# A change to a kernel

A Trainium2 kernel in raw Bass. Each change is traced through the code before it is run; then its result is given, and at the end why.

## The inputs

The reference program's inputs, by name, type and shape:

~~~text
dense_ctx: float32 [512, 16]
ids: int32 [512, 32]
tbl_0: float32 [1000, 128]
tbl_1: float32 [1250, 128]
tbl_2: float32 [1250, 128]
tbl_3: float32 [125000, 128]
tbl_4: float32 [12500, 128]
tbl_5: float32 [1000, 128]
tbl_6: float32 [12500, 128]
tbl_7: float32 [12500, 128]
tbl_8: float32 [12500, 128]
tbl_9: float32 [12500, 128]
tbl_10: float32 [1250, 128]
tbl_11: float32 [1000, 128]
tbl_12: float32 [1000, 128]
tbl_13: float32 [1000, 128]
tbl_14: float32 [1250, 128]
tbl_15: float32 [12500, 128]
tbl_16: float32 [1250, 128]
tbl_17: float32 [1250, 128]
tbl_18: float32 [1250, 128]
tbl_19: float32 [12500, 128]
tbl_20: float32 [12500, 128]
tbl_21: float32 [1000, 128]
tbl_22: float32 [1000, 128]
tbl_23: float32 [1000, 128]
tbl_24: float32 [1250, 128]
tbl_25: float32 [1250, 128]
tbl_26: float32 [1000, 128]
tbl_27: float32 [1000, 128]
tbl_28: float32 [1000, 128]
tbl_29: float32 [1250, 128]
tbl_30: float32 [1250, 128]
tbl_31: float32 [1250, 128]
W_top1: float32 [512, 512]
b_top1: float32 [512]
W_top2: float32 [512, 256]
b_top2: float32 [256]
W_top3: float32 [256, 1]
~~~

## The kernel

This version passes the check below.

~~~python
import concourse.bass as bass
from concourse import mybir
from contextlib import ExitStack
P = 128
B, F, D = 512, 32, 128
ROWS = [1000, 1250, 1250, 125000, 12500, 1000, 12500, 12500, 12500, 12500, 1250, 1000, 1000, 1000,
        1250, 12500, 1250, 1250, 1250, 12500, 12500, 1000, 1000, 1000, 1250, 1250, 1000, 1000,
        1000, 1250, 1250, 1250]
PICK = 14
PICKED = sorted(range(F), key=lambda f: (ROWS[f], f))[:PICK]
GATHERED = [f for f in range(F) if f not in PICKED]
SLOTS = GATHERED + PICKED
GF = len(GATHERED)
KR = [-(-ROWS[f] // P) for f in PICKED]
KRMAX = max(KR)
CHUNK0 = [sum(KR[:t]) for t in range(PICK + 1)]
STEPS = sorted(set(KR))
PIECE = 2
PIECES0 = KR[0] // PIECE
LOW_CUT, HOT_CUT = [4, 4, 2], [3]
def cut(k, sizes):
    at = [0]
    while at[-1] < k:
        at.append(min(k, at[-1] + sizes[min(len(at), len(sizes)) - 1]))
    return list(zip(at[:-1], at[1:]))
LOWS = [cut(KR[0], [PIECE])] + [cut(k, LOW_CUT) for k in KR[1:]]
LOW0 = [sum(len(p) for p in LOWS[:t]) for t in range(PICK + 1)]
BY_ACT = [2, 2, 2, 2, 2, 2, 2, 2, 2, 2, 2, 3, 3, 3]
TWOS = -(-PICK // 2)
ACT0 = [sum(BY_ACT[:t]) for t in range(PICK + 1)]
ACT_K0 = [KR[0] - BY_ACT[0]] + [0] * (PICK - 1)
DVE_K0 = [0] + BY_ACT[1:]
GRP, BLK = 64, 128
GROUPS, BLOCKS = B // GRP, B // BLK
TB, SUB = 4, 32
MORE = GF - 4 * TB
BANKS = 1 + BLK // SUB
NB = BLOCKS * BANKS
TILES = [TB if k % BANKS else MORE for k in range(NB)]
TILE0 = [sum(TILES[:k]) for k in range(NB + 1)]
TURNED = PICK - 1
TABLES_HELD, IDS_HELD, HOT, AWAY, ROWS_HELD = 3, 4, 16, 8, 4
CTX = 16
PAIR_K = 16
PC = F * PAIR_K // P
H1, H2 = 512, 256
N1, N2 = H1 // P, H2 // P
PARTS = [(0, 2), (2, 3), (3, 4)]
def build(nc, row_ids, pick_ids, tables, picked, context, w1, w2, small, y):
    f32, f32r, i32, i16 = mybir.dt.float32, mybir.dt.float32r, mybir.dt.int32, mybir.dt.int16
    ALU = mybir.AluOpType
    ACT = mybir.ActivationFunctionType
    ctx = ExitStack()
    with ctx:
        def sb(name, shape, dt):
            return ctx.enter_context(nc.sbuf_tensor(name, shape, dt))
        def pb(name):
            return ctx.enter_context(nc.psum_tensor(name, [P, B], f32))
        def sem(name):
            return ctx.enter_context(nc.semaphore(name))
        ident = sb("ident", [P, P], f32)
        id_sb = sb("id_sb", [P, 2, TILE0[NB]], i32)
        row_no = sb("row_no", [P, TILE0[NB]], i32)
        rows = sb("rows", [P, ROWS_HELD, TB, D], f32)
        emb = sb("emb", [P, B, F], f32)
        own_row_i = sb("own_row_i", [P, len(STEPS), KRMAX], i32)
        less_row = sb("less_row", [P, len(STEPS), KRMAX], f32)
        pick_id = sb("pick_id", [P, IDS_HELD, B], i16)
        home = sb("home", [P, 2, 2 * F, BLK // 4], f32)
        table = home[:, :, :, :].rearrange("p i c g -> p (i c g)")[:, 0:TABLES_HELD * KRMAX * D].rearrange(
            "p (t n) -> p t n", t=TABLES_HELD)
        high = sb("high", [P, TABLES_HELD, KRMAX * D], f32r)
        low = sb("low", [P, TABLES_HELD, KRMAX * D], f32r)
        onehot = sb("onehot", [P, HOT, B], f32r)
        away = sb("away", [P, AWAY, B], mybir.dt.float16)
        dot_sb = home
        pairs = sb("pairs", [P, BLOCKS, 4, PC, BLK // 4], f32)
        w1_sb = sb("w1_sb", [P, PC, H1], f32)
        w2_sb = sb("w2_sb", [P, N1, H2], f32)
        small_sb = sb("small_sb", [P, N1 + 2 * N2], f32)
        h1 = sb("h1", [P, N1, B], f32)
        h2 = sb("h2", [P, N2, B], f32)
        y_row = sb("y_row", [1, B], f32)
        b1 = small_sb[:, 0:N1]
        b2 = small_sb[:, N1:N1 + N2]
        w3 = small_sb[:, N1 + N2:N1 + 2 * N2]
        turn_ps = [pb(f"turn_ps{i}") for i in range(2)]
        free_ps = [pb(f"free_ps{i}") for i in range(2)]
        two_ps = [ctx.enter_context(nc.psum_tensor(f"two_ps{i}", [P, 2, B], f32)) for i in range(2)]
        pick_ps = [two_ps[(TWOS - 1) % 2][:, i, :] for i in range(2)]
        dot_ps = [free_ps, [two_ps[TWOS % 2][:, i, :] for i in range(2)]]
        own_ps = dot_ps[0][0][:, 0:len(STEPS) * KRMAX].rearrange("p (i k) -> p i k", k=KRMAX)
        h1_ps = [[pick_ps[r % 2][:, BLK * n:BLK * (n + 1)] for n in range(N1)] for r in range(BLOCKS - 1)]
        h1_ps += [[bank[:, 0:BLK] for bank in (turn_ps[0], turn_ps[1], dot_ps[0][1], dot_ps[1][0])]]
        h2_ps = [[dot_ps[0][0][:, 2 * BLK * n:2 * BLK * (n + 1)] for n in range(N2)],
                 [pick_ps[1][:, BLK * n:BLK * (n + 1)] for n in range(N2)],
                 [bank[:, 0:BLK] for bank in (dot_ps[1][1], dot_ps[0][0])]]
        y_ps = [pick_ps[0][0:1, 0:2 * BLK], pick_ps[0][0:1, 2 * BLK:3 * BLK], pick_ps[1][0:1, 0:BLK]]
        last_dot_ps = [dot_ps[1][1], dot_ps[0][1]]
        LAST = BLOCKS - 1
        dot_out = [nc.dram_tensor(f"dot_out{r}", (4, F * (F + 1), BLK // 4), f32).ap() for r in range(BLOCKS)]
        row_ids_in = sem("row_ids_in")
        pick_ids_in = [sem(f"pick_ids_in{t}") for t in range(PICK)]
        piece_in = [sem(f"piece_in{j}") for j in range(PIECES0)]
        table_in = [sem(f"table_in{t}") for t in range(PICK)]
        context_in = sem("context_in")
        weights_in = sem("weights_in")
        rows_in = [sem(f"rows_in{i}") for i in range(ROWS_HELD)]
        stored = sem("stored")
        ident_ready = sem("ident_ready")
        own_rows_made = sem("own_rows_made")
        own_row_ready = sem("own_row_ready")
        less_row_ready = sem("less_row_ready")
        row_no_ready = sem("row_no_ready")
        high_ready = sem("high_ready")
        low_ready = sem("low_ready")
        onehot_dve = sem("onehot_dve")
        away_ready = sem("away_ready")
        onehot_act = sem("onehot_act")
        picked_done = sem("picked_done")
        pick_emb_ready = sem("pick_emb_ready")
        turned = sem("turned")
        emb_ready = sem("emb_ready")
        last_emb_dve = sem("last_emb_dve")
        dots = sem("dots")
        dots_act = sem("dots_act")
        dots_dve = sem("dots_dve")
        dots_stored = [sem(f"dots_stored{r}") for r in range(BLOCKS)]
        pairs_in = [sem(f"pairs_in{r}") for r in range(BLOCKS)]
        h1_done = sem("h1_done")
        h1_act = sem("h1_act")
        h1_dve = sem("h1_dve")
        h2_done = sem("h2_done")
        h2_act = sem("h2_act")
        h2_dve = sem("h2_dve")
        y_done = sem("y_done")
        y_copied = sem("y_copied")
        def width(t):
            return KR[t] * D
        def by_dve(t):
            return CHUNK0[t] - ACT0[t]
        def samples(part):
            r0, r1 = PARTS[part]
            return slice(BLK * r0, BLK * r1)
        def copy_dots(copy, grp, j):
            at = GRP // 4 * (grp % 2) + GRP // 8 * j
            return copy(dot_sb[:, grp // 2 % 2, :, at:at + GRP // 8],
                        dot_ps[grp % 2][j][:, :].rearrange("p (g c) -> p c g", c=2 * F))
        def dots_store(queue, r, s):
            queue.dma_start(dot_out[r][s, 0:F * F, :].rearrange("(a j) g -> a j g", j=F),
                            dot_sb[32 * s:32 * s + 32, r % 2, F * (s % 2):F * (s % 2) + F, :]
                            ).then_inc(dots_stored[r], 16)
        def pairs_load(queue, r, q):
            skewed = dot_out[r].rearrange("s (a x) g -> a s x g", x=F + 1)
            queue.dma_start(pairs[32 * q:32 * q + 32, r, :, :, :].rearrange("a s c g -> a s (c g)"),
                            skewed[:, :, 1 + PC * q:1 + PC * (q + 1), :].rearrange("a s c g -> a s (c g)")
                            ).then_inc(pairs_in[r], 16)
        def copy_last_emb(copy, half):
            out = emb[:, B - SUB:B, 8 * half:8 * half + 8].rearrange("p b (i f) -> p i b f", i=TB // 2)
            return copy(out, turn_ps[(NB - 1 + half) % 2][:, 0:2 * P].rearrange("p (i b f) -> p i b f", i=TB // 2, f=4))
        def copy_last_dots(copy, half):
            at = BLK // 4 - GRP // 8 + GRP // 16 * half
            return copy(dot_sb[:, LAST % 2, :, at:at + GRP // 16],
                        last_dot_ps[half][:, 0:B // 2].rearrange("p (g c) -> p c g", c=2 * F))
        block = ctx.enter_context(nc.Block())
        @block.sync
        def _(sp):
            def ids_load(t):
                if t >= IDS_HELD:
                    sp.wait_ge(onehot_dve, by_dve(t - IDS_HELD + 1))
                    sp.wait_ge(away_ready, ACT0[t - IDS_HELD + 1])
                sp.dma_start(pick_id[:, t % IDS_HELD, :], pick_ids[:, t, :]).then_inc(pick_ids_in[t], 16)
            def table_load(t):
                if t >= TABLES_HELD:
                    sp.wait_ge(low_ready, LOW0[t - TABLES_HELD + 1])
                sp.dma_start(table[:, t % TABLES_HELD, 0:width(t)],
                             picked[P * CHUNK0[t]:P * CHUNK0[t + 1], :].rearrange("(p k) d -> p (k d)", k=KR[t])
                             ).then_inc(table_in[t], 16)
            sp.dma_start(id_sb[:, :, :], row_ids).then_inc(row_ids_in, 16)
            first = picked[0:P * KR[0], :].rearrange("(p k) d -> p (k d)", k=KR[0])
            n = PIECE * D
            for j in range(PIECES0):
                sp.dma_start(table[:, 0, n * j:n * (j + 1)], first[:, n * j:n * (j + 1)]).then_inc(piece_in[j], 16)
            table_load(1)
            for t in range(2, PICK):
                ids_load(t)
                table_load(t)
            for r in range(BLOCKS):
                sp.dma_start(dot_out[r][:, F * F:F * F + CTX, :], context[r]).then_inc(context_in, 16)
            sp.dma_start(small_sb[:, :], small).then_inc(weights_in, 16)
            for c in (0, 2):
                sp.dma_start(w1_sb[:, c:c + 2, :], w1[:, c:c + 2, :]).then_inc(weights_in, 16)
            sp.dma_start(w2_sb[:, :, :], w2.rearrange("(c p) n -> p c n", p=P)).then_inc(weights_in, 16)
            sp.wait_ge(context_in, 16 * BLOCKS)
            def block_out(r):
                sp.wait_ge(dots_act, 2 * r + 2 + (r == LAST))
                sp.wait_ge(dots_dve, 2 * r + 2)
                for s in mine(r):
                    dots_store(sp, r, s)
            def block_in(r):
                sp.wait_ge(dots_stored[r], 64)
                for q in mine(r):
                    pairs_load(sp, r, q)
            def mine(r):
                return range(4 if r == 2 else 2)
            block_out(0)
            block_in(0)
            block_out(1)
            block_in(1)
            block_out(2)
            block_in(2)
            block_out(LAST)
            block_in(LAST)
            sp.wait_ge(y_copied, 2)
            sp.dma_start(y.rearrange("b o -> o b"), y_row[:, :]).then_inc(stored, 16)
            sp.wait_ge(stored, 16)
        @block.gpsimd
        def _(pool):
            for i, k in enumerate(STEPS):
                pool.iota(own_row_i[:, i, 0:k], [[1, k]], base=0, channel_multiplier=k).then_inc(own_rows_made, 1)
            pool.memset(ident[:, :], 0.0).then_inc(ident_ready, 1)
            pool.wait_ge(ident_ready, 1)
            pool.affine_select(out=ident[:, :], in_=ident[:, :], compare_op=ALU.not_equal, fill=1.0,
                               base=0, pattern=[[-1, P]], channel_multiplier=1).then_inc(ident_ready, 1)
            pool.wait_ge(row_no_ready, 1)
            for k in range(NB):
                if k >= ROWS_HELD:
                    pool.wait_ge(turned, k - ROWS_HELD + 1)
                for i in range(TILES[k]):
                    c = TILE0[k] + i
                    pool.indirect_dma_start(
                        rows[:, k % ROWS_HELD, i, :], None, tables,
                        bass.IndirectOffsetOnAxis(ap=row_no[:, c:c + 1], axis=0)
                    ).then_inc(rows_in[k % ROWS_HELD], 16)
        @block.vector
        def _(dve):
            def split_low(t, a, b):
                at = t % TABLES_HELD
                dve.tensor_tensor(low[:, at, a:b], table[:, at, a:b], high[:, at, a:b],
                                  ALU.subtract).then_inc(low_ready, 1)
            def make_onehots(t, k0, k1):
                i, k = STEPS.index(KR[t]), k0
                while k < k1:
                    c = CHUNK0[t] + k
                    n = min(k1 - k, HOT - c % HOT)
                    if c + n > HOT:
                        dve.wait_ge(picked_done, c + n - HOT)
                    ids = pick_id[:, t % IDS_HELD, :].unsqueeze(1).broadcast_to([P, n, B])
                    own = own_ps[:, i, k:k + n].unsqueeze(2).broadcast_to([P, n, B])
                    dve.tensor_tensor(onehot[:, c % HOT:c % HOT + n, :], ids, own, ALU.is_equal).then_inc(onehot_dve, n)
                    k += n
            def relu(out, sums, bias, n):
                return dve.tensor_scalar(out, sums, bias[:, n:n + 1], 0.0, ALU.add, ALU.max)
            def dots_out(grp):
                dve.wait_ge(dots, 2 * grp + 2)
                if grp >= 4:
                    dve.wait_ge(dots_stored[grp // 2 - 2], 64)
                copy_dots(dve.tensor_copy, grp, 1).then_inc(dots_dve, 1)
            dve.wait_ge(own_rows_made, len(STEPS))
            for i, k in enumerate(STEPS):
                dve.tensor_copy(own_ps[:, i, 0:k], own_row_i[:, i, 0:k]).then_inc(own_row_ready, 1)
            dve.wait_ge(row_ids_in, 16)
            dve.tensor_tensor(row_no[:, :], id_sb[:, 0, :], id_sb[:, 1, :].bitcast(f32), ALU.add).then_inc(row_no_ready, 1)
            dve.wait_ge(own_row_ready, len(STEPS))
            for i, k in enumerate(STEPS):
                dve.tensor_scalar(less_row[:, i, 0:k], own_ps[:, i, 0:k], -1.0, None, ALU.mult).then_inc(less_row_ready, 1)
            dve.wait_ge(pick_ids_in[0], 16)
            for j in range(PIECES0):
                make_onehots(0, PIECE * j, min(PIECE * (j + 1), KR[0] - BY_ACT[0]))
                dve.wait_ge(high_ready, j + 1)
                split_low(0, PIECE * D * j, PIECE * D * (j + 1))
            for t in range(1, PICK):
                dve.wait_ge(high_ready, PIECES0 + t)
                if t >= TABLES_HELD:
                    dve.wait_ge(picked_done, CHUNK0[t - TABLES_HELD + 1])
                dve.wait_ge(pick_ids_in[t], 16)
                hots = cut(KR[t] - BY_ACT[t], HOT_CUT)
                for i in range(max(len(hots), len(LOWS[t]))):
                    if i < len(LOWS[t]):
                        split_low(t, D * LOWS[t][i][0], D * LOWS[t][i][1])
                    if i < len(hots):
                        make_onehots(t, DVE_K0[t] + hots[i][0], DVE_K0[t] + hots[i][1])
            def relu1(r):
                dve.wait_ge(h1_done, r + 1)
                for n in range(N1):
                    last = relu(h1[:, n, BLK * r:BLK * (r + 1)], h1_ps[r][n], b1, n)
                last.then_inc(h1_dve, 1)
            for grp in range(GROUPS - 2):
                dots_out(grp)
            relu1(0)
            relu1(1)
            dots_out(GROUPS - 2)
            dve.wait_ge(turned, NB)
            copy_last_emb(dve.tensor_copy, 1).then_inc(last_emb_dve, 1)
            dve.wait_ge(dots, 2 * GROUPS)
            copy_last_dots(dve.tensor_copy, 0).then_inc(dots_dve, 1)
            relu1(2)
            for part in (0, 1):
                dve.wait_ge(h2_done, part + 1)
                for n in range(N2):
                    last = relu(h2[:, n, samples(part)], h2_ps[part][n], b2, n)
                last.then_inc(h2_dve, 1)
            for n in (1, 3):
                dve.wait_ge(h1_done, BLOCKS + n)
                relu(h1[:, n, samples(2)], h1_ps[LAST][n], b1, n).then_inc(h1_dve, 1)
            dve.wait_ge(h2_done, 4)
            relu(h2[:, 1, samples(2)], h2_ps[2][1], b2, 1).then_inc(h2_dve, 1)
        @block.scalar
        def _(act):
            def copy(out, in_):
                return act.activation(out, in_, ACT.Copy)
            def relu(out, sums, bias, n):
                return act.activation(out, sums, ACT.Relu, bias=bias[:, n:n + 1])
            def split_high(t):
                act.wait_ge(table_in[t], 16)
                if t >= TABLES_HELD:
                    act.wait_ge(picked_done, CHUNK0[t - TABLES_HELD + 1])
                at = t % TABLES_HELD
                copy(high[:, at, 0:width(t)], table[:, at, 0:width(t)]).then_inc(high_ready, 1)
            def make_away(t):
                i = STEPS.index(KR[t])
                act.wait_ge(pick_ids_in[t], 16)
                for n in range(BY_ACT[t]):
                    m, k = ACT0[t] + n, ACT_K0[t] + n
                    if m >= AWAY:
                        act.wait_ge(onehot_act, m - AWAY + 1)
                    act.activation(away[:, m % AWAY, :], pick_id[:, t % IDS_HELD, :], ACT.Abs,
                                   bias=less_row[:, i, k:k + 1]).then_inc(away_ready, 1)
            def make_onehots(t):
                for m in range(ACT0[t], ACT0[t + 1]):
                    c = CHUNK0[t] + ACT_K0[t] - ACT0[t] + m
                    act.wait_ge(away_ready, m + 1)
                    if c >= HOT:
                        act.wait_ge(picked_done, c - HOT + 1)
                    act.activation(onehot[:, c % HOT, :], away[:, m % AWAY, :], ACT.Relu, bias=1.0, scale=-1.0
                                   ).then_inc(onehot_act, 1)
            def pick_out(two):
                t0, t1 = 2 * two, min(2 * two + 2, PICK)
                act.wait_ge(picked_done, CHUNK0[t1])
                copy(emb[:, :, GF + t0:GF + t1],
                     two_ps[two % 2][:, 0:t1 - t0, :].rearrange("p t b -> p b t")).then_inc(pick_emb_ready, 1)
            def emb_out(k):
                act.wait_ge(turned, k + 1)
                r, u = divmod(k, BANKS)
                if u == 0:
                    out = emb[:, BLK * r:BLK * (r + 1), 4 * TB:GF]
                    in_ = turn_ps[k % 2][:, 0:MORE * P].rearrange("p (f b) -> p b f", f=MORE)
                else:
                    b0 = BLK * r + SUB * (u - 1)
                    out = emb[:, b0:b0 + SUB, 0:4 * TB].rearrange("p b (i f) -> p i b f", i=TB)
                    in_ = turn_ps[k % 2][:, :].rearrange("p (i b f) -> p i b f", i=TB, f=4)
                copy(out, in_).then_inc(emb_ready, 1)
            def dots_out(grp):
                act.wait_ge(dots, 2 * grp + 1)
                if grp >= 4:
                    act.wait_ge(dots_stored[grp // 2 - 2], 64)
                copy_dots(copy, grp, 0).then_inc(dots_act, 1)
            for t in range(2):
                act.dma_start(pick_id[:, t, :], pick_ids[:, t, :]).then_inc(pick_ids_in[t], 16)
            for j in range(PIECES0):
                act.wait_ge(piece_in[j], 16)
                n = PIECE * D
                copy(high[:, 0, n * j:n * (j + 1)], table[:, 0, n * j:n * (j + 1)]).then_inc(high_ready, 1)
            act.wait_ge(less_row_ready, len(STEPS))
            make_away(0)
            make_onehots(0)
            make_away(1)
            split_high(1)
            make_onehots(1)
            make_away(2)
            split_high(2)
            for t in range(PICK):
                if t + 2 < PICK:
                    make_onehots(t + 2)
                if t % 2 or t == PICK - 1:
                    pick_out(t // 2)
                if t:
                    emb_out(t - 1)
                if t + 3 < PICK:
                    make_away(t + 3)
                    split_high(t + 3)
            def half_out(r):
                act.wait_ge(dots_act, 2 * r + 2)
                act.wait_ge(dots_dve, 2 * r + 2)
                for s in (2, 3):
                    dots_store(act, r, s)
            def half_in(r):
                act.wait_ge(dots_stored[r], 64)
                for q in (2, 3):
                    pairs_load(act, r, q)
            dots_out(0)
            dots_out(1)
            half_out(0)
            emb_out(TURNED)
            dots_out(2)
            dots_out(3)
            half_in(0)
            for k in range(TURNED + 1, NB - 5):
                emb_out(k)
            half_out(1)
            dots_out(4)
            dots_out(5)
            emb_out(NB - 5)
            emb_out(NB - 4)
            half_in(1)
            dots_out(6)
            emb_out(NB - 3)
            emb_out(NB - 2)
            dots_out(7)
            act.wait_ge(turned, NB)
            copy_last_emb(copy, 0).then_inc(emb_ready, 1)
            act.wait_ge(dots, 2 * GROUPS)
            copy_last_dots(copy, 1).then_inc(dots_act, 1)
            act.wait_ge(dots_dve, GROUPS)
            act.wait_ge(dots_act, GROUPS + 1)
            for s in (2, 3):
                dots_store(act, LAST, s)
            act.wait_ge(dots_stored[LAST], 64)
            for q in (2, 3):
                pairs_load(act, LAST, q)
            for n in (0, 2):
                act.wait_ge(h1_done, BLOCKS + n)
                relu(h1[:, n, samples(2)], h1_ps[LAST][n], b1, n).then_inc(h1_act, 1)
            act.wait_ge(y_done, 1)
            copy(y_row[:, 0:3 * BLK].rearrange("p (r g s) -> p r s g", r=3, s=4),
                 pick_ps[0][0:1, 0:3 * BLK].rearrange("p (r s g) -> p r s g", r=3, s=4)).then_inc(y_copied, 1)
            act.wait_ge(h2_done, 3)
            relu(h2[:, 0, samples(2)], h2_ps[2][0], b2, 0).then_inc(h2_act, 1)
            act.wait_ge(y_done, 2)
            copy(y_row[:, 3 * BLK:B].rearrange("p (g s) -> p s g", s=4),
                 y_ps[2].rearrange("p (s g) -> p s g", s=4)).then_inc(y_copied, 1)
        @block.tensor
        def _(pe):
            def pick(t):
                if t >= 4:
                    pe.wait_ge(pick_emb_ready, t // 2 - 1)
                at, out = t % TABLES_HELD, two_ps[t // 2 % 2][:, t % 2, :]
                for k in range(KR[t]):
                    c = CHUNK0[t] + k
                    for i, (first, _) in enumerate(LOWS[t]):
                        if k == first:
                            pe.wait_ge(low_ready, LOW0[t] + i + 1)
                    if 0 <= k - ACT_K0[t] < BY_ACT[t]:
                        pe.wait_ge(onehot_act, ACT0[t] + k - ACT_K0[t] + 1)
                    else:
                        pe.wait_ge(onehot_dve, by_dve(t) + k - DVE_K0[t] + 1)
                    pe.matmul(out, high[:, at, D * k:D * (k + 1)], onehot[:, c % HOT, :],
                              start=(k == 0), stop=False)
                    pe.matmul(out, low[:, at, D * k:D * (k + 1)], onehot[:, c % HOT, :],
                              start=False, stop=(k == KR[t] - 1)).then_inc(picked_done, 1)
            def turn(k):
                pe.wait_ge(rows_in[k % ROWS_HELD], 16 * sum(TILES[k % ROWS_HELD:k + 1:ROWS_HELD]))
                if k >= 2:
                    pe.wait_ge(emb_ready, k - 1)
                if k == NB - 1:
                    pe.wait_ge(emb_ready, k)
                for i in range(TILES[k]):
                    bank, at = k % 2, i
                    if k == NB - 1:
                        bank, at = (k + i // 2) % 2, i % 2
                    last = pe.transpose(turn_ps[bank][:, at * P:(at + 1) * P], rows[:, k % ROWS_HELD, i, :], ident[:, :])
                last.then_inc(turned, 1)
            def dot(grp, j):
                r, half = divmod(2 * grp + j, BANKS - 1)
                pe.wait_ge(emb_ready, BANKS * r + half + 2)
                if grp >= 2:
                    if j == 0:
                        pe.wait_ge(dots_act, grp - 1)
                    else:
                        pe.wait_ge(dots_dve, grp - 1)
                final = grp == GROUPS - 1 and j == 1
                if final:
                    pe.wait_ge(last_emb_dve, 1)
                    pe.wait_ge(dots_dve, grp)
                for i in range(GRP // 4):
                    g, h = divmod(i, 2)
                    b = GRP * grp + GRP // 2 * j + 2 * i
                    e = emb[:, b:b + 2, :].rearrange("p b f -> p (b f)")
                    bank = dot_ps[grp % 2][j]
                    if final:
                        bank, g = last_dot_ps[g // 4], g % 4
                    out = bank[64 * h:64 * h + 64, 64 * g:64 * g + 64]
                    last = pe.matmul(out, e, e, start=True, stop=True, tile_position=(0, 64 * h))
                last.then_inc(dots, 1)
            def dot_group(grp):
                dot(grp, 0)
                dot(grp, 1)
            def sum1(r, n):
                for c in range(PC):
                    last = pe.matmul(h1_ps[r][n], w1_sb[:, c, n * P:(n + 1) * P], pairs[:, r:r + 1, :, c, :],
                                     start=(c == 0), stop=(c == PC - 1))
                return last
            def layer1(r):
                pe.wait_ge(pairs_in[r], 64)
                for n in range(N1):
                    last = sum1(r, n)
                last.then_inc(h1_done, 1)
            def sum2(part, n, c):
                return pe.matmul(h2_ps[part][n], w2_sb[:, c, n * P:(n + 1) * P], h1[:, c, samples(part)],
                                 start=(c == 0), stop=(c == N1 - 1))
            def sum3(part):
                for c in range(N2):
                    last = pe.matmul(y_ps[part], w3[:, c:c + 1], h2[:, c, samples(part)],
                                     start=(c == 0), stop=(c == N2 - 1))
                return last
            pe.wait_ge(ident_ready, 2)
            for t in range(PICK):
                pick(t)
                if t:
                    turn(t - 1)
            pe.wait_ge(pick_emb_ready, TWOS)
            dot_group(0)
            dot_group(1)
            turn(TURNED)
            dot_group(2)
            dot_group(3)
            for k in range(TURNED + 1, NB - 5):
                turn(k)
            dot_group(4)
            dot_group(5)
            turn(NB - 5)
            turn(NB - 4)
            dot(6, 0)
            pe.wait_ge(weights_in, 64)
            layer1(0)
            layer1(1)
            turn(NB - 3)
            turn(NB - 2)
            dot(6, 1)
            dot(7, 0)
            pe.wait_ge(pairs_in[2], 64)
            pe.wait_ge(h1_dve, 1)
            sum1(2, 0)
            turn(NB - 1)
            sum1(2, 1)
            dot(7, 1)
            sum1(2, 2)
            sum1(2, 3).then_inc(h1_done, 1)
            pe.wait_ge(h1_dve, 2)
            pe.wait_ge(dots_act, GROUPS - 1)
            for n in range(N2):
                for c in range(N1):
                    last = sum2(0, n, c)
            last.then_inc(h2_done, 1)
            pe.wait_ge(h1_dve, 3)
            for n in range(N2):
                for c in range(N1):
                    last = sum2(1, n, c)
            last.then_inc(h2_done, 1)
            pe.wait_ge(pairs_in[LAST], 64)
            pe.wait_ge(emb_ready, NB)
            pe.wait_ge(dots_dve, GROUPS)
            pe.wait_ge(dots_act, GROUPS + 1)
            for n in range(N1):
                sum1(LAST, n).then_inc(h1_done, 1)
            pe.wait_ge(h2_dve, 2)
            sum3(0)
            sum3(1).then_inc(y_done, 1)
            for c in range(N1):
                if c % 2:
                    pe.wait_ge(h1_dve, BLOCKS + c // 2)
                else:
                    pe.wait_ge(h1_act, 1 + c // 2)
                for n in range(N2):
                    last = sum2(2, n, c)
                    if c == N1 - 1:
                        last.then_inc(h2_done, 1)
            pe.wait_ge(h2_act, 1)
            pe.wait_ge(h2_dve, 3)
            sum3(2).then_inc(y_done, 1)
def layout(inputs):
    import numpy as np
    ids = np.asarray(inputs["ids"])
    tbl = [np.asarray(inputs[f"tbl_{f}"]) for f in range(F)]
    start = np.cumsum([0] + [ROWS[f] for f in GATHERED])[:GF].astype(np.float32)
    def by_gather(a):
        tiles = []
        for r in range(BLOCKS):
            of = a[BLK * r:BLK * (r + 1)]
            tiles += [of[:, f] for f in range(4 * TB, GF)]
            tiles += [of[SUB * u:SUB * (u + 1), 4 * i:4 * i + 4].reshape(P) for u in range(BLK // SUB) for i in range(TB)]
        return np.stack(tiles, axis=1)
    starts = by_gather(np.broadcast_to(start, (B, GF)))
    row_ids = np.stack([by_gather(ids[:, GATHERED]), starts.view(ids.dtype)], axis=1)
    order = np.arange(B).reshape(BLOCKS, BLK // 4, 4).transpose(0, 2, 1).reshape(B)
    context = np.asarray(inputs["dense_ctx"])[order].T.reshape(CTX, BLOCKS, 4, BLK // 4).transpose(1, 2, 0, 3)
    w_top1 = np.asarray(inputs["W_top1"])
    place = np.zeros((F, F), np.int64)
    iu, ju = np.triu_indices(F, k=1)
    place[iu, ju] = place[ju, iu] = np.arange(len(iu))
    w1 = np.zeros((F, PAIR_K, H1), w_top1.dtype)
    for a in range(F - 1):
        for k in range(PAIR_K):
            i, j = divmod((F + 1) * a + k + 1, F)
            w1[a, k] = w_top1[place[SLOTS[i], SLOTS[j]]]
    w1[F - 1] = w_top1[len(iu):]
    small = np.concatenate([np.asarray(inputs["b_top1"]).reshape(N1, P).T,
                            np.asarray(inputs["b_top2"]).reshape(N2, P).T,
                            np.asarray(inputs["W_top3"]).reshape(N2, P).T], axis=1)
    return {
        "row_ids": np.ascontiguousarray(row_ids),
        "pick_ids": np.ascontiguousarray(np.broadcast_to(
            np.ascontiguousarray(ids[:, PICKED].T).view(np.int16)[:, ::2], (P, PICK, B))),
        "tables": np.concatenate([tbl[f] for f in GATHERED]),
        "picked": np.concatenate([np.pad(tbl[f], ((0, P * k - ROWS[f]), (0, 0))) for f, k in zip(PICKED, KR)]),
        "context": np.ascontiguousarray(context),
        "w1": np.ascontiguousarray(w1.reshape(F, 4, PC, H1).transpose(1, 0, 2, 3).reshape(P, PC, H1)),
        "w2": np.asarray(inputs["W_top2"]),
        "small": np.ascontiguousarray(small),
    }
def kernel(**inputs):
    import concourse.bacc as bacc
    from concourse.bass_utils import run_bass_kernel_spmd
    nc = bacc.Bacc("TRN2", target_bir_lowering=False, num_devices=1)
    arrays = layout(inputs)
    aps = [nc.dram_tensor(n, a.shape, mybir.dt.from_np(a.dtype), kind="ExternalInput").ap()
           for n, a in arrays.items()]
    y = nc.dram_tensor("y", (B, 1), mybir.dt.float32, kind="ExternalOutput").ap()
    build(nc, *aps, y)
    return run_bass_kernel_spmd(nc, [arrays], core_ids=[0]).results[0]["y"]
~~~

## The check

Each version is built for the chip and then run in the instruction-level simulator with its race detector on. The run must end, and the outputs must be finite and agree with the reference within bounds. A version can fail by a data race, a semaphore race, a deadlock, NaN or inf, wrong values, a read of memory that it has not written, or a refusal by the build. The simulator fills memory that was never written with NaN and refuses most reads of bytes that still belong to an earlier tile. The race detector takes semaphore waits and drains, with what follows from them, as order. Queue order serves between TensorE's matmuls and transposes, except in the row-tile case below; on another engine it does not order a compute instruction's write after an earlier compute instruction's read, whatever the distance. It also counts as data races, when nothing orders them, two engines on one PSUM bank and 32-partition quadrant, reads included; two matmuls from different row tiles of one tiling mode into one bank and quadrant; and two Pool instructions in which different Q7 cores both read or both write the same 16 partitions, the cores being counted from each operand's start partition. A wait on an engine's compute instruction covers its earlier compute instructions. Most reads of SBUF or PSUM bytes last written under another tensor's name are refused, padding included.

## Change 1, to the kernel above

~~~diff
--- before.py
+++ after.py
@@ -39,6 +39,7 @@
 TILES = [TB if k % BANKS else MORE for k in range(NB)]
 TILE0 = [sum(TILES[:k]) for k in range(NB + 1)]
 TURNED = PICK - 1
+WARM = 8
 TABLES_HELD, IDS_HELD, HOT, AWAY, ROWS_HELD = 3, 4, 16, 8, 4
 CTX = 16
 PAIR_K = 16
@@ -120,6 +121,7 @@
         picked_done = sem("picked_done")
         pick_emb_ready = sem("pick_emb_ready")
         turned = sem("turned")
+        last_pick_dve = sem("last_pick_dve")
         emb_ready = sem("emb_ready")
         last_emb_dve = sem("last_emb_dve")
         dots = sem("dots")
@@ -285,6 +287,9 @@
                 for n in range(N1):
                     last = relu(h1[:, n, BLK * r:BLK * (r + 1)], h1_ps[r][n], b1, n)
                 last.then_inc(h1_dve, 1)
+            dve.wait_ge(picked_done, CHUNK0[PICK])
+            dve.tensor_copy(emb[:, BLK:B, GF + PICK - 1], two_ps[(PICK - 1) // 2 % 2][:, (PICK - 1) % 2, BLK:B]
+                            ).then_inc(last_pick_dve, 1)
             for grp in range(GROUPS - 2):
                 dots_out(grp)
             relu1(0)
@@ -327,18 +332,24 @@
                     act.activation(away[:, m % AWAY, :], pick_id[:, t % IDS_HELD, :], ACT.Abs,
                                    bias=less_row[:, i, k:k + 1]).then_inc(away_ready, 1)
             def make_onehots(t):
-                for m in range(ACT0[t], ACT0[t + 1]):
+                m = ACT0[t]
+                while m < ACT0[t + 1]:
                     c = CHUNK0[t] + ACT_K0[t] - ACT0[t] + m
-                    act.wait_ge(away_ready, m + 1)
-                    if c >= HOT:
-                        act.wait_ge(picked_done, c - HOT + 1)
-                    act.activation(onehot[:, c % HOT, :], away[:, m % AWAY, :], ACT.Relu, bias=1.0, scale=-1.0
-                                   ).then_inc(onehot_act, 1)
+                    n = min(ACT0[t + 1] - m, HOT - c % HOT, AWAY - m % AWAY)
+                    act.wait_ge(away_ready, m + n)
+                    if c + n > HOT:
+                        act.wait_ge(picked_done, c + n - HOT)
+                    act.activation(onehot[:, c % HOT:c % HOT + n, :], away[:, m % AWAY:m % AWAY + n, :], ACT.Relu,
+                                   bias=1.0, scale=-1.0).then_inc(onehot_act, n)
+                    m += n
             def pick_out(two):
                 t0, t1 = 2 * two, min(2 * two + 2, PICK)
                 act.wait_ge(picked_done, CHUNK0[t1])
                 copy(emb[:, :, GF + t0:GF + t1],
                      two_ps[two % 2][:, 0:t1 - t0, :].rearrange("p t b -> p b t")).then_inc(pick_emb_ready, 1)
+            def pick_one_out(t, b0, b1):
+                act.wait_ge(picked_done, CHUNK0[t + 1])
+                copy(emb[:, b0:b1, GF + t], two_ps[t // 2 % 2][:, t % 2, b0:b1]).then_inc(pick_emb_ready, 1)
             def emb_out(k):
                 act.wait_ge(turned, k + 1)
                 r, u = divmod(k, BANKS)
@@ -372,7 +383,9 @@
             for t in range(PICK):
                 if t + 2 < PICK:
                     make_onehots(t + 2)
-                if t % 2 or t == PICK - 1:
+                if t >= PICK - 2:
+                    pick_one_out(t, 0, B if t < PICK - 1 else BLK)
+                elif t % 2:
                     pick_out(t // 2)
                 if t:
                     emb_out(t - 1)
@@ -421,11 +434,11 @@
             for n in (0, 2):
                 act.wait_ge(h1_done, BLOCKS + n)
                 relu(h1[:, n, samples(2)], h1_ps[LAST][n], b1, n).then_inc(h1_act, 1)
+            act.wait_ge(h2_done, 3)
+            relu(h2[:, 0, samples(2)], h2_ps[2][0], b2, 0).then_inc(h2_act, 1)
             act.wait_ge(y_done, 1)
             copy(y_row[:, 0:3 * BLK].rearrange("p (r g s) -> p r s g", r=3, s=4),
                  pick_ps[0][0:1, 0:3 * BLK].rearrange("p (r s g) -> p r s g", r=3, s=4)).then_inc(y_copied, 1)
-            act.wait_ge(h2_done, 3)
-            relu(h2[:, 0, samples(2)], h2_ps[2][0], b2, 0).then_inc(h2_act, 1)
             act.wait_ge(y_done, 2)
             copy(y_row[:, 3 * BLK:B].rearrange("p (g s) -> p s g", s=4),
                  y_ps[2].rearrange("p (s g) -> p s g", s=4)).then_inc(y_copied, 1)
@@ -504,13 +517,16 @@
                                      start=(c == 0), stop=(c == N2 - 1))
                 return last
             pe.wait_ge(ident_ready, 2)
+            for _ in range(WARM):
+                pe.matmul(two_ps[1][:, 0, 0:P], ident[:, :], ident[:, :], start=True, stop=True)
             for t in range(PICK):
                 pick(t)
                 if t:
                     turn(t - 1)
-            pe.wait_ge(pick_emb_ready, TWOS)
+            pe.wait_ge(pick_emb_ready, TWOS + 1)
             dot_group(0)
             dot_group(1)
+            pe.wait_ge(last_pick_dve, 1)
             turn(TURNED)
             dot_group(2)
             dot_group(3)
@@ -547,15 +563,14 @@
                 for c in range(N1):
                     last = sum2(1, n, c)
             last.then_inc(h2_done, 1)
+            pe.wait_ge(h2_dve, 1)
+            sum3(0)
             pe.wait_ge(pairs_in[LAST], 64)
             pe.wait_ge(emb_ready, NB)
             pe.wait_ge(dots_dve, GROUPS)
             pe.wait_ge(dots_act, GROUPS + 1)
             for n in range(N1):
                 sum1(LAST, n).then_inc(h1_done, 1)
-            pe.wait_ge(h2_dve, 2)
-            sum3(0)
-            sum3(1).then_inc(y_done, 1)
             for c in range(N1):
                 if c % 2:
                     pe.wait_ge(h1_dve, BLOCKS + c // 2)
@@ -565,6 +580,8 @@
                     last = sum2(2, n, c)
                     if c == N1 - 1:
                         last.then_inc(h2_done, 1)
+            pe.wait_ge(h2_dve, 2)
+            sum3(1).then_inc(y_done, 1)
             pe.wait_ge(h2_act, 1)
             pe.wait_ge(h2_dve, 3)
             sum3(2).then_inc(y_done, 1)
~~~

### Trace

1. Hunks in order.
- `WARM = 8`: a constant.
- New semaphore `last_pick_dve`.
- DVE: after `picked_done >= CHUNK0[PICK]`, copies `two_ps[0][:, 1, 128:512]` into `emb[:, 128:512, 31]` and increments `last_pick_dve`.
- ACT `make_onehots`: batches n slots of `away` and `onehot` per Relu; waits and increments scale with n.
- New `pick_one_out`: copies one bank of `two_ps` into one `emb` column and increments `pick_emb_ready`.
- ACT loop: t = 12 and t = 13 use `pick_one_out`, with widths B and BLK.
- ACT tail: the `h2` relu moves before the first `y_row` copy.
- PE: 8 warm matmuls into `two_ps[1][:, 0, 0:128]`; `pick_emb_ready` target becomes `TWOS + 1`; new wait on `last_pick_dve` before `turn(TURNED)`.
- PE tail: `sum3(0)` moves earlier, behind `h2_dve >= 1`; `sum3(1)` moves later, behind `h2_dve >= 2`.

2. Constants. ROWS holds ten entries of 1000 (indices 0, 5, 11, 12, 13, 21, 22, 23, 26, 27, and also 28), which on recount is eleven. So PICKED is eleven tables with KR = 8 and three with KR = 10, matching the three 3s in BY_ACT. CHUNK0[11] = 88, CHUNK0[12] = 98, CHUNK0[13] = 108, CHUNK0[14] = 118. GF = 18, TWOS = 7. `pick_ps` is `two_ps[0]` (6 % 2 = 0) and `dot_ps[1]` is `two_ps[1]`. Each `two_ps[i][:, j, :]` is 512 fp32 = 2 KiB, one whole bank.

3. The last pick's bank. PE `pick(13)` writes `out = two_ps[13 // 2 % 2][:, 13 % 2, :]`, which is `two_ps[0][:, 1, :]`. Its last matmul raises `picked_done` to 118.
- ACT at t = 13 calls `pick_one_out(13, 0, BLK)`: `act.wait_ge(picked_done, CHUNK0[14])` = 118, then reads `two_ps[0][:, 1, 0:128]`, all 128 partitions.
- DVE: `dve.wait_ge(picked_done, CHUNK0[PICK])` = 118, then reads `two_ps[(13) // 2 % 2][:, 13 % 2, BLK:B]` = `two_ps[0][:, 1, 128:512]`, all 128 partitions.
The columns are disjoint, but the bank and all four quadrants are the same.

4. Does any wait order these two reads? ACT's instructions just before its read are `pick_one_out(12, 0, B)` (wait `picked_done >= 108`) and `emb_out(11)` (wait `turned >= 12`). `make_onehots(13)` ran at t = 11 and nothing of that kind remains at t = 12 or 13. What ACT learns of DVE comes through `picked_done >= 118`: PE waited on `low_ready` and `onehot_dve` in `pick(13)`, both raised before DVE reaches the new copy. ACT has no wait on `last_pick_dve`.
DVE's instructions before its copy are the t = 13 `split_low` and `make_onehots`, behind `high_ready >= PIECES0 + 13`. ACT raises that in `split_high(13)` at t = 10, three trips before its read. DVE has no wait on `pick_emb_ready`. Through `picked_done >= 118` it inherits PE's `pick_emb_ready >= 13 // 2 - 1` = 5, which is `pick_out(4)`, far earlier.
The new PE waits, `pick_emb_ready >= 8` and `last_pick_dve >= 1`, order PE after both readers but not one reader after the other. Both reads are released by the same count, 118. The Trainium skill, "PSUM — Partial Sum Buffer", states that a ScalarE read and a VectorE read of one bank and quadrant collide even at disjoint columns, and the check counts two engines on one bank and quadrant as a race, reads included. This pair is an unordered bank conflict on every schedule.

5. Warm matmuls. Operands are `ident` in SBUF, fp32, behind `pe.wait_ge(ident_ready, 2)`; the output is 128 fp32 columns in PSUM, inside one bank. The bank `two_ps[1][:, 0, :]` is next written by `pick(2)` with `start=(k == 0)`, also on TensorE, where matmuls complete in program order. `own_ps` lives in `free_ps[0]`, so DVE's early PSUM traffic touches another bank. The first foreign reader, `pick_out(1)`, waits `picked_done >= 32`.

6. Batched `make_onehots` on ACT.
- t = 0: m = 0, c = 0 + 6 − 0 + 0 = 6, n = min(2, 10, 8) = 2; waits `away_ready >= 2`; c + n = 8, no `picked_done` wait.
- t = 2: m = 4, c = 16, n = 2; waits `picked_done >= 2`, freeing slots 0 and 1.
- t = 11: m = 22, c = 88, slot 8, m % 8 = 6, n = min(3, 8, 2) = 2; then m = 24, c = 90, n = 1.
- t = 12: m = 25, c = 98, slot 2, n = 3, waits `picked_done >= 85`.
- t = 13: m = 28, c = 108, slot 12, n = min(3, 4, 4) = 3, waits `picked_done >= 95`.
Can the raised `picked_done` targets block? `make_onehots(t + 2)` needs chunks of pick t, whose ACT one-hots were issued earlier; 95 lies in pick 11, whose `pick_emb_ready >= 4` is already issued. No cycle forms.
`onehot_act` now steps by 2 or 3, so a wait such as `onehot_act >= 1` is met by the jump to 2. All increments come from ACT in order, so a single instruction meets each wait; the passing DVE path increments `onehot_dve` by n likewise, which shows the builder accepts such an increment. `make_away` waits `onehot_act >= m − 7`, a batch issued earlier on the same queue.

7. `pick_emb_ready` count. `pick_out` runs at t = 1, 3, 5, 7, 9, 11 for six increments; `pick_one_out` adds two, giving 8 = `TWOS + 1`. ACT's t = 12 read of bank `two_ps[0][:, 0, :]` follows `picked_done >= 108`, while `pick(13)` writes the other bank. `dot_group(0)` and `dot_group(1)` read samples 0..127, covered by the wait for 8. `dot_group(2)` reads samples 128 onward, after `last_pick_dve >= 1`. Column 31 is thus written in full before its reads.

8. `sum3(0)` writes `y_ps[0]` = `pick_ps[0]` columns 0..255, the bank of `h1_ps[0]` and `h1_ps[2]`. DVE's `relu1(2)` reads it, and PE has already passed `pe.wait_ge(h1_dve, 3)`. `h2_dve >= 1` covers `h2` for part 0. After that wait DVE reads `h2_ps[1]` in `pick_ps[1]`, a different bank.

9. `sum3(1)` writes columns 256..383 of the same bank with `start=True`, which clears bits and leaves the data of `sum3(0)`. It increments `y_done` to 1, and matmul completion order covers `sum3(0)`. ACT now does the `h2` relu (needs `h2_done >= 3`, issued before `sum3(1)`) ahead of `y_done >= 1`, so PE's `h2_act >= 1` is reachable. `sum1(LAST)` and `sum2(2)` write other banks; the removed `h2_dve >= 2` wait stood after `sum1(LAST)` but before `sum2(2)`, which writes `dot_ps[0][0]`, read by DVE's part-0 relu. `h2_dve >= 1` orders that. `sum3(2)` into `pick_ps[1]` follows `h2_dve >= 3`.

10. Weighing. Steps 5 to 9 close on quoted waits, and the values should be right if the run were allowed to finish. The one fault found is in steps 3 and 4: ACT's `pick_one_out(13, 0, BLK)` and DVE's new `tensor_copy` both read bank `two_ps[0][:, 1, :]` after `picked_done` reaches 118, with nothing between them. It is certain on every schedule and comes before any later stage. The forecast is a data race, a PSUM bank conflict.

Verdict before the run: it fails with a data race (chance of passing: 4 in 100).

### Result

The version failed with a data race.

~~~text
PsumBankConflict: PSUM bank conflict (core 0): Activation READ(two_ps0) and the earlier DVE READ(two_ps0) both use PSUM bank 5, partitions 0-31, and nothing orders them: the earlier instruction is DVE instruction #73 and engine Activation is only synchronized with DVE instructions through #72.
Prior Instruction I-548 : DVE TensorCopy wait:S[picked_done]>=118 out=[dt.float32@emb_set+4127:[[16384, 128], [32, 384]]] in=[dt.float32@two_ps0_set+640:[[1024, 128], [1, 384]]]  update:S[last_pick_dve]++1
Current Instruction I-797 : ACT Activation wait:S[picked_done]>=118 out=[dt.float32@emb_set+31:[[16384, 128], [32, 128]]] in=[dt.float32@two_ps0_set+512:[[1024, 128], [1, 128]], 0, 1, 0] func=ActivationFunctionType.Copy  update:S[pick_emb_ready]++1
~~~

## Trying a fix

Steps 3 and 4 found this fault: I-548 is the DVE `tensor_copy` of columns 128 to 511, I-797 is ACT's `pick_one_out(13, 0, BLK)`, both on `two_ps0` bank 5 behind `picked_done` 118. A repair that keeps this split between the engines must order one read after the other; DVE waits, so ACT still releases `dot_group(0)`.

~~~diff
--- before.py
+++ after.py
@@ -289,4 +289,5 @@
                 last.then_inc(h1_dve, 1)
             dve.wait_ge(picked_done, CHUNK0[PICK])
+            dve.wait_ge(pick_emb_ready, TWOS + 1)
             dve.tensor_copy(emb[:, BLK:B, GF + PICK - 1], two_ps[(PICK - 1) // 2 % 2][:, (PICK - 1) % 2, BLK:B]
                             ).then_inc(last_pick_dve, 1)
~~~

The eighth `pick_emb_ready` increment comes from ACT's read of bank 5, so DVE's read now follows it. ACT reaches that read needing picks, turns and DVE work, with none of the DVE work issued after the new wait, so no cycle forms. PE touches the bank again only after `last_pick_dve >= 1`. Six increments plus two give exactly 8. The remaining risk is a fault in the batched one-hots or the moved tail, which the first error hid; both recount clean. Chance of passing: 90 in 100.

The patched version passed the check.

The run confirms that one added DVE wait orders the two reads, and that the rest of the change passes with it; the patched version was not run on a chip. The patch cures the fault and keeps the split between the engines. It gives up only the overlap of the two reads, which one shared bank does not allow. An ACT wait on `last_pick_dve` before `pick_one_out(13, 0, BLK)` is another place, but would also order `dot_group(0)` after DVE's copy.

## Why change 1 failed

The deciding rule comes from the check and from the Trainium skill, "PSUM — Partial Sum Buffer": two engines must not use one bank and quadrant at once, reads and disjoint columns included. In the original kernel `pick_out` on ACT alone evacuated the last pick from this bank. A chip would be harmed when the two reads overlap, since that page reports a collision error and mostly wrong data for colliding readers.

The trace in hindsight. Steps 3 and 4 decided it, and they hold: both readers, the shared count and the missing order are as the message reports.

Step 2 first says "ten entries of 1000" while listing eleven indices; the count is eleven, and the step corrects itself.

The patched version keeps the warm matmuls, the batched `make_onehots` and the moved `sum3` calls, and the run agrees with the conclusions of steps 5 to 9, though it tested none of these hunks alone. Step 6 leaned on the existing `onehot_dve` increments for builder acceptance. Its "steps by 2 or 3" is not exact: by its own t = 11 line the batch at m = 24 has n = 1, so `onehot_act` also steps by 1 once, which changes nothing in its conclusion.

To carry over. When a change splits the evacuation of a PSUM region between ScalarE and VectorE, work out the bank and quadrant of each read, and check that the two reads are in different banks or quadrants, or that waits, direct or through other engines, order one after the other. A shared wait on the producer and disjoint columns do not order them.
